# A change to a kernel

A Trainium2 kernel in Tile. Each change is traced through the code before it is run; then its result is given, and at the end why.

## The kernel

This version passes the check below.

~~~python
import math
from contextlib import ExitStack
import concourse.bass as bass
import concourse.tile as tile
from concourse import mybir
from concourse.masks import make_identity
from concourse._compat import with_exitstack
F32 = mybir.dt.float32
I32 = mybir.dt.int32
F32R = mybir.dt.float32r
AF = mybir.ActivationFunctionType
ALU = mybir.AluOpType
AX = mybir.AxisListType
P = 128
H = 16
HD = 8
G = 4
SL = H // G
W = 32
NEG = -1e30
LN_EPS = 1e-5
RMS_EPS = 1e-6
TOPK_EPS = 1e-9
LOOPS = 2
TOP_K = 2
@with_exitstack
def kernel_body(
    ctx: ExitStack,
    tc: tile.TileContext,
    x: bass.AP,
    a0_wq: bass.AP,
    a0_wk: bass.AP,
    a0_wv: bass.AP,
    f0_gate: bass.AP,
    f0_up: bass.AP,
    f0_down: bass.AP,
    a1_wq: bass.AP,
    a1_wk: bass.AP,
    a1_wv: bass.AP,
    a1_gq: bass.AP,
    a1_bq: bass.AP,
    a1_gk: bass.AP,
    a1_bk: bass.AP,
    a1_wo: bass.AP,
    a1_bo: bass.AP,
    f1_norm: bass.AP,
    f1_router: bass.AP,
    f1_w1: bass.AP,
    f1_w3: bass.AP,
    f1_w2: bass.AP,
    out: bass.AP,
):
    nc = tc.nc
    B, S, D = x.shape
    NT = S // P
    HID = f0_gate.shape[0]
    NHC = HID // P
    E, _, F = f1_w1.shape
    NFC = F // P
    assert D == P and S == 512 and NT == 4 and NFC == 2
    const = ctx.enter_context(tc.tile_pool(name="const", bufs=1))
    wpool = ctx.enter_context(tc.tile_pool(name="wpool", bufs=1))
    pads = ctx.enter_context(tc.tile_pool(name="pads", bufs=1))
    xs = ctx.enter_context(tc.tile_pool(name="xs", bufs=2))
    work = ctx.enter_context(tc.tile_pool(name="work", bufs=2))
    small = ctx.enter_context(tc.tile_pool(name="small", bufs=2))
    ps_w = ctx.enter_context(tc.tile_pool(name="ps_w", bufs=3, space=bass.MemoryType.PSUM))
    ps_a = ctx.enter_context(tc.tile_pool(name="ps_a", bufs=2, space=bass.MemoryType.PSUM))
    def wide(name):
        return ps_w.tile([P, 2, 512], F32, tag="wide", name=name)
    def acc_tile(name):
        return ps_a.tile([P, 512], F32, tag="acc", name=name)
    ident = const.tile([P, P], F32, name="ident")
    make_identity(nc, ident)
    mhalf = const.tile([P, NT], F32, name="mhalf")
    nc.gpsimd.memset(mhalf, -0.5)
    ones_r = const.tile([P, P], F32R, name="ones_r")
    nc.gpsimd.memset(ones_r.bitcast(F32), 1.0)
    maskw = const.tile([P, S], F32, name="maskw")
    nc.gpsimd.memset(maskw, 0.0)
    nc.gpsimd.affine_select(
        out=maskw[:, S - P : S], in_=maskw[:, S - P : S], pattern=[[-1, P]],
        compare_op=ALU.is_ge, fill=NEG, base=0, channel_multiplier=1,
    )
    before = const.tile([P, E, E], F32, name="before")
    nc.gpsimd.memset(before, 1.0)
    nc.gpsimd.affine_select(
        out=before, in_=before, pattern=[[1, E], [-1, E]],
        compare_op=ALU.is_gt, fill=0.0, base=0, channel_multiplier=0,
    )
    def load_x(b):
        xt = xs.tile([P, NT, D], F32, tag="x0", name=f"x0_{b}")
        nc.sync.dma_start(xt, x[b].rearrange("(t p) d -> p t d", p=P))
        return xt
    next_x = load_x(0)
    def row(src, n, name):
        t = const.tile([P, n], F32, name=name)
        nc.scalar.dma_start(t, src.unsqueeze(0).to_broadcast([P, n]))
        return t
    def transposed(dst, blocks):
        for i in range(0, len(blocks), 4):
            part = blocks[i : i + 4]
            pt = wide("pt_w")
            for j, blk in enumerate(part):
                nc.tensor.transpose(pt[:, 0, j * P : (j + 1) * P], blk, ident)
            nc.vector.tensor_copy(dst[:, i * P : (i + len(part)) * P], pt[:, 0, : len(part) * P])
    def attn_weights(ws, name):
        raw = work.tile([P, len(ws), D], F32, tag="e", name=f"raw_{name}", bufs=4)
        for i, w in enumerate(ws):
            (nc.sync, nc.scalar)[i % 2].dma_start(raw[:, i, :], w)
        t = wpool.tile([P, len(ws) * D], F32, name=f"wT_{name}")
        transposed(t, [raw[:, i, :] for i in range(len(ws))])
        return t
    w0T = attn_weights([a0_wq, a0_wk, a0_wv], "a0")
    def int_weights(w, nblk, name):
        raw = work.tile([P, nblk, P], I32, tag="qkn", name=f"rawi_{name}", bufs=1)
        nc.sync.dma_start(raw, w)
        fl = work.tile([P, nblk, P], F32, tag="sq", name=f"rawf_{name}", bufs=1)
        nc.vector.tensor_copy(fl, raw)
        nc.vector.tensor_scalar(fl, fl, 1.0 / 127.0, None, ALU.mult)
        t = wpool.tile([P, nblk * P], F32, name=f"wT_{name}")
        transposed(t, [fl[:, i, :] for i in range(nblk)])
        return t
    wgT = int_weights(f0_gate.rearrange("(c p) d -> p c d", p=P), NHC, "gate")
    wuT = int_weights(f0_up.rearrange("(c p) d -> p c d", p=P), NHC, "up")
    wdT = int_weights(f0_down.rearrange("d (c h) -> d c h", h=P), NHC, "down")
    w1T = attn_weights([a1_wq, a1_wk, a1_wv, a1_wo], "a1")
    w1_heads = w1T[:, : 2 * D].rearrange("p (h d) -> p h d", d=HD)
    w1_mean = small.tile([P, 2 * H], F32, tag="wmean", name="w1_mean", bufs=1)
    nc.vector.tensor_reduce(w1_mean, w1_heads, AX.X, ALU.add)
    nc.vector.scalar_tensor_tensor(
        w1_heads, w1_mean.unsqueeze(2).to_broadcast([P, 2 * H, HD]), -1.0 / HD, w1_heads, ALU.mult, ALU.add
    )
    bo_r = row(a1_bo, D, "bo_r")
    norm_r = row(f1_norm, D, "norm_r")
    gains = const.tile([P, 2, H, HD], F32, name="gains")
    shifts = const.tile([P, 2, H, HD], F32, name="shifts")
    for i, (g, b) in enumerate(((a1_gq, a1_bq), (a1_gk, a1_bk))):
        for dst, src in ((gains, g), (shifts, b)):
            r = row(src, HD, f"row_{src.name if hasattr(src, 'name') else ''}{i}_{dst is gains}")
            nc.vector.tensor_copy(dst[:, i], r.unsqueeze(1).to_broadcast([P, H, HD]))
    router_sb = wpool.tile([P, E], F32, name="router_sb")
    nc.scalar.dma_start(router_sb, f1_router)
    w1_sb = wpool.tile([P, E, F], F32, name="w1_sb")
    w3_sb = wpool.tile([P, E, F], F32, name="w3_sb")
    w2_sb = wpool.tile([P, E, NFC, D], F32, name="w2_sb")
    nc.sync.dma_start(w1_sb, f1_w1.rearrange("e d f -> d e f"))
    nc.scalar.dma_start(w3_sb, f1_w3.rearrange("e d f -> d e f"))
    nc.sync.dma_start(w2_sb.rearrange("p e c d -> p (e c) d"), f1_w2.rearrange("e (c p) d -> p (e c) d", p=P))
    mps = [pads.tile([P, NT * G, W], F32, name=f"mpad{k}") for k in range(2)]
    for t in mps:
        nc.gpsimd.memset(t, 0.0)
    qkv_pads = []
    for i in range(2):
        qk = pads.tile([P, 2, NT, H, W], F32, name=f"qk{i}")
        vp = pads.tile([P, NT, H, W], F32, name=f"vpad{i}")
        nc.gpsimd.memset(vp, 0.0)
        nc.gpsimd.memset(vp.rearrange("p t h w -> p (t h) w")[:, :, HD : HD + 1], 1.0)
        qkv_pads.append((qk, vp))
    def rsqrt(dst, src, n):
        nc.gpsimd.tensor_tensor(dst, src, mhalf[:, :n], ALU.pow)
    def layernorm(src, name, tag="xn", bufs=2):
        st = small.tile([P, NT, 6], F32, tag="st", name=f"st_{name}")
        mv = small.tile([P, NT, 2], F32, tag="mv", name=f"mv_{name}")
        for t in range(NT):
            nc.vector.bn_stats(st[:, t, :], src[:, t, :])
        for t in range(NT):
            nc.vector.bn_aggr(mv[:, t, :], st[:, t, :])
        rs = small.tile([P, NT], F32, tag="rs", name=f"rs_{name}")
        nc.gpsimd.tensor_scalar(rs, mv[:, :, 1], LN_EPS, None, ALU.add)
        rsqrt(rs, rs, NT)
        xn = work.tile([P, NT, D], F32, tag=tag, name=f"{tag}_{name}", bufs=bufs)
        for t in range(NT):
            nc.vector.tensor_scalar(
                xn[:, t, :], src[:, t, :], mv[:, t, 0:1], rs[:, t : t + 1], ALU.subtract, ALU.mult
            )
        return xn
    def feature_major(src, name, tag="xT"):
        pt = wide(f"pt_{name}")
        for t in range(NT):
            nc.tensor.transpose(pt[:, 0, t * P : (t + 1) * P], src[:, t, :], ident)
        xT = work.tile([P, S], F32, tag=tag, name=f"{tag}_{name}")
        nc.scalar.copy(xT, pt[:, 0, :])
        return xT
    def project(xT, wT, name):
        qk, v = wide(f"pj_{name}"), acc_tile(f"pv_{name}")
        for t in range(NT):
            for i, dst in enumerate((qk[:, 0], qk[:, 1], v)):
                nc.tensor.matmul(
                    dst[:, t * P : (t + 1) * P], xT[:, t * P : (t + 1) * P], wT[:, i * D : (i + 1) * D],
                    start=True, stop=True,
                )
        return qk, v
    def put_v(v, vp):
        nc.scalar.copy(
            vp.rearrange("p t h w -> p (t h) w")[:, :, :HD], v.rearrange("p (r d) -> p r d", d=HD)
        )
    def put_halves(src, qk):
        rows = qk.rearrange("p i t h (a w) -> p i (t h) a w", a=2)
        q = src[0].unsqueeze(2).to_broadcast([P, NT * H * HD, 2])
        nc.scalar.copy(rows[:, 0, :, 0, :].bitcast(F32R), q)
        nc.vector.tensor_tensor(rows[:, 0, :, 1, :].bitcast(F32R), q, rows[:, 0, :, 0, :], ALU.subtract)
        k = src[1].rearrange("p (r d) -> p r d", d=HD).unsqueeze(2).to_broadcast([P, NT * H, 2, HD])
        parts = qk[:, 1].rearrange("p t h (a d c) -> p (t h a) d c", a=2, c=2)
        nc.scalar.copy(parts[:, :, :, 0].bitcast(F32R), k)
        nc.vector.tensor_tensor(parts[:, :, :, 1].bitcast(F32R), k, parts[:, :, :, 0], ALU.subtract)
    def rsqrt_newton(y, x, n, name):
        t = small.tile([P, n], F32, tag="nwt", name=f"nwt_{name}")
        nc.vector.tensor_scalar(t.bitcast(I32), x.bitcast(I32), 1, None, ALU.logical_shift_right)
        nc.vector.tensor_scalar(y.bitcast(I32), t.bitcast(I32), -1.0, float(0x5F3759DF), ALU.mult, ALU.add)
        for _ in range(3):
            nc.vector.scalar_tensor_tensor(t, x, -0.5, y, ALU.mult, ALU.mult)
            nc.vector.tensor_tensor(t, t, y, ALU.mult)
            nc.vector.scalar_tensor_tensor(y, t, 1.5, y, ALU.add, ALU.mult)
    def put_qk_normed(pj, qk, name):
        n = 2 * NT * H
        src = pj.rearrange("p i (r d) -> p (i r) d", d=HD)
        sq = work.tile([P, n, HD], F32, tag="sq", name=f"sq_{name}", bufs=1)
        nc.scalar.activation(sq, src, AF.Square)
        var = small.tile([P, n], F32, tag="lnv", name=f"lnv_{name}")
        nc.vector.tensor_reduce(var, sq, AX.X, ALU.add)
        nc.vector.tensor_scalar(var, var, 1.0 / HD, LN_EPS, ALU.mult, ALU.add)
        rs = small.tile([P, n], F32, tag="lnr", name=f"lnr_{name}")
        rsqrt_newton(rs, var, n, name)
        rows = work.tile([P, n, HD], F32, tag="qkn", name=f"qkn_{name}", bufs=1)
        nc.vector.tensor_tensor(rows, src, rs.unsqueeze(2).to_broadcast([P, n, HD]), ALU.mult)
        by_token = rows.rearrange("p (i t h) d -> p i t (h d)", i=2, t=NT)
        for i in range(2):
            for vec, op in ((gains, ALU.mult), (shifts, ALU.add)):
                v = vec[:, i].rearrange("p h d -> p (h d)").unsqueeze(1).to_broadcast([P, NT, D])
                nc.gpsimd.tensor_tensor(by_token[:, i], by_token[:, i], v, op)
        flat = rows.rearrange("p (i r) d -> p i (r d)", i=2)
        put_halves((flat[:, 0], flat[:, 1]), qk)
    def attention(qk, vp, o, causal, scale, name):
        def first(s, state):
            pt = wide(f"pqk_{name}_{s}")
            for i in range(2):
                for t in range(NT):
                    src = qk[:, i, t, s * G : (s + 1) * G].rearrange("p g w -> p (g w)")
                    nc.tensor.transpose(pt[:, i, t * P : (t + 1) * P], src, ident)
            qkT = work.tile([P, 2, S], F32R, tag="qkT", name=f"qkT_{name}_{s}")
            nc.scalar.copy(qkT, pt)
            yield
            mx = small.tile([P, NT, G], F32, tag="mx", name=f"mx_{name}_{s}")
            for t in range(NT):
                n = (t + 1) * P if causal else S
                for gp in range(G // 2):
                    sc = wide(f"s1_{name}_{s}_{t}_{gp}")
                    for j in range(2):
                        r = (2 * gp + j) * W
                        nc.tensor.matmul(
                            sc[:, j, :n], qkT[r : r + W, 0, t * P : (t + 1) * P], qkT[r : r + W, 1, :n],
                            start=True, stop=True,
                        )
                    if not causal:
                        nc.vector.tensor_reduce(mx[:, t, 2 * gp : 2 * gp + 2], sc, AX.X, ALU.max)
                    else:
                        for j in range(2):
                            junk = work.tile([P, S], F32, tag="junk", name=f"junk_{name}_{s}_{t}_{gp}_{j}", bufs=1)
                            nc.vector.tensor_tensor_reduce(
                                out=junk[:, :n], in0=sc[:, j, :n], in1=maskw[:, S - n :],
                                scale=1.0, scalar=-3.0e38, op0=ALU.add, op1=ALU.max,
                                accum_out=mx[:, t, 2 * gp + j : 2 * gp + j + 1],
                            )
                    yield
            mp = mps[s % 2]
            mxf = mx.rearrange("p t g -> p (t g)")
            nc.vector.tensor_scalar(mp[:, :, 0].bitcast(F32R), mxf, -1.0, None, ALU.mult)
            nc.vector.scalar_tensor_tensor(
                mp[:, :, 1].bitcast(F32R), mxf, -1.0, mp[:, :, 0], ALU.mult, ALU.subtract
            )
            pm = wide(f"pm_{name}_{s}")
            for t in range(NT):
                nc.tensor.transpose(
                    pm[:, 0, t * P : (t + 1) * P],
                    mp[:, t * G : (t + 1) * G, :].rearrange("p g w -> p (g w)"), ident,
                )
            qmT = work.tile([P, S], F32R, tag="qmT", name=f"qmT_{name}_{s}")
            nc.scalar.copy(qmT, pm[:, 0, :])
            state[s] = (qkT, qmT)
            yield
        def second(s, state):
            qkT, qmT = state.pop(s)
            acc = acc_tile(f"acc_{name}_{s}")
            for c in range(NT):
                q0 = c * P if causal else 0
                es = [None, None]
                for gp in (1, 0):
                    sc = wide(f"s2_{name}_{s}_{c}_{gp}")
                    for j in range(2):
                        r = (2 * gp + j) * W
                        nc.tensor.matmul(
                            sc[:, j, q0:], qkT[r : r + W, 1, c * P : (c + 1) * P], qkT[r : r + W, 0, q0:],
                            start=True, stop=False,
                        )
                    for j in range(2):
                        r = (2 * gp + j) * W
                        nc.tensor.matmul(
                            sc[:, j, q0:], ones_r[r : r + 2, :], qmT[r : r + 2, q0:], start=False, stop=True
                        )
                    e = work.tile([P, 2, S], F32, tag="e", name=f"e_{name}_{s}_{c}_{gp}", bufs=4)
                    nc.scalar.activation(e[:, :, q0:], sc[:, :, q0:], AF.Exp, scale=scale)
                    if causal:
                        nc.gpsimd.affine_select(
                            out=e[:, :, q0 : q0 + P], in_=e[:, :, q0 : q0 + P], pattern=[[0, 2], [1, P]],
                            compare_op=ALU.is_ge, fill=0.0, base=0, channel_multiplier=-1,
                        )
                    es[gp] = e
                    yield
                for g in range(G):
                    nc.tensor.matmul(
                        acc[g * W : (g + 1) * W, q0:], vp[:, c, s * G + g, :], es[g // 2][:, g % 2, q0:],
                        start=(c == 0), stop=(c == NT - 1),
                    )
                yield
            oT = work.tile([P, S], F32, tag="oT", name=f"oT_{name}_{s}")
            nc.scalar.copy(oT, acc)
            po = wide(f"po_{name}_{s}")
            for t in range(NT):
                nc.tensor.transpose(po[:, 0, t * P : (t + 1) * P], oT[:, t * P : (t + 1) * P], ident)
            heads = po[:, 0, :].rearrange("p (t g w) -> p (t g) w", g=G, w=W)
            rden = small.tile([P, NT * G], F32, tag="rden", name=f"rden_{name}_{s}")
            nc.vector.reciprocal(rden, heads[:, :, HD])
            nc.vector.tensor_tensor(
                o[:, :, s * G * HD : (s + 1) * G * HD].rearrange("p t (g d) -> p t g d", d=HD),
                heads[:, :, :HD].rearrange("p (t g) d -> p t g d", g=G),
                rden.rearrange("p (t g) -> p t g", g=G).unsqueeze(3).to_broadcast([P, NT, G, HD]),
                ALU.mult,
            )
            yield
        state = {}
        for s in range(SL + 1):
            live = []
            if s < SL:
                live.append(first(s, state))
            if s > 0:
                live.append(second(s - 1, state))
            while live:
                for g in list(live):
                    try:
                        next(g)
                        yield
                    except StopIteration:
                        live.remove(g)
    def front(b, xt, result):
        qk, vp = qkv_pads[0]
        xn = layernorm(xt, f"a{b}")
        xT = feature_major(xn, f"a{b}")
        yield
        pj, pv = project(xT, w0T, f"a{b}")
        put_halves((pj[:, 0], pj[:, 1]), qk)
        put_v(pv, vp)
        yield
        o = work.tile([P, NT, D], F32, tag="o", name=f"o_a{b}")
        yield from attention(qk, vp, o, False, 1.0 / math.sqrt(D), f"a{b}")
        x1 = xs.tile([P, NT, D], F32, tag="x1", name=f"x1_{b}")
        nc.gpsimd.tensor_tensor(x1, xt, o, ALU.add)
        xn = layernorm(x1, f"f{b}")
        xT = feature_major(xn, f"f{b}")
        yield
        hT = work.tile([P, NHC, S], F32, tag="hT", name=f"hT_{b}", bufs=1)
        for c in range(NHC):
            gu = wide(f"gu_{b}_{c}")
            nc.tensor.matmul(gu[:, 0, :], wgT[:, c * P : (c + 1) * P], xT, start=True, stop=True)
            nc.tensor.matmul(gu[:, 1, :], wuT[:, c * P : (c + 1) * P], xT, start=True, stop=True)
            th = work.tile([P, S], F32, tag="th", name=f"th_{b}_{c}")
            nc.scalar.activation(th, gu[:, 0, :], AF.Tanh, scale=0.5)
            nc.vector.scalar_tensor_tensor(th, th, 1.0, gu[:, 0, :], ALU.add, ALU.mult)
            nc.vector.tensor_tensor(hT[:, c, :], th, gu[:, 1, :], ALU.mult)
            yield
        po = acc_tile(f"fo_{b}")
        for t in range(NT):
            for c in range(NHC):
                nc.tensor.matmul(
                    po[:, t * P : (t + 1) * P], hT[:, c, t * P : (t + 1) * P], wdT[:, c * P : (c + 1) * P],
                    start=(c == 0), stop=(c == NHC - 1),
                )
        x2 = xs.tile([P, NT, D], F32, tag="x2", name=f"x2_{b}")
        nc.vector.scalar_tensor_tensor(
            x2.rearrange("p t d -> p (t d)"), po, 0.5, x1.rearrange("p t d -> p (t d)"), ALU.mult, ALU.add
        )
        yield
        qk, vp = qkv_pads[1]
        xn = layernorm(x2, f"c{b}")
        xT = feature_major(xn, f"c{b}")
        yield
        pj, pv = project(xT, w1T, f"c{b}")
        put_v(pv, vp)
        put_qk_normed(pj, qk, f"c{b}")
        yield
        o = work.tile([P, NT, D], F32, tag="o", name=f"o_c{b}")
        yield from attention(qk, vp, o, True, 1.0, f"c{b}")
        x2b = work.tile([P, NT, D], F32, tag="x2b", name=f"x2b_{b}", bufs=1)
        nc.gpsimd.tensor_tensor(x2b, x2, bo_r.unsqueeze(1).to_broadcast([P, NT, D]), ALU.add)
        oT = feature_major(o, f"o{b}")
        po = acc_tile(f"ao_{b}")
        for t in range(NT):
            nc.tensor.matmul(
                po[:, t * P : (t + 1) * P], oT[:, t * P : (t + 1) * P], w1T[:, 3 * D : 4 * D], start=True, stop=True
            )
        x3 = xs.tile([P, NT, D], F32, tag="x3", name=f"x3_{b}")
        nc.vector.tensor_tensor(
            x3.rearrange("p t d -> p (t d)"), po, x2b.rearrange("p t d -> p (t d)"), ALU.add
        )
        result.append(x3)
        yield
    def route(zT, name):
        n = NT * E
        pl = wide(f"pl_{name}")
        for t in range(NT):
            nc.tensor.matmul(
                pl[:, 0, t * E : (t + 1) * E], zT[:, t * P : (t + 1) * P], router_sb, start=True, stop=True
            )
        logits = pl[:, 0, :n].rearrange("p (t e) -> p t e", e=E)
        stat = small.tile([P, NT], F32, tag="stat", name=f"stat_{name}")
        nc.vector.tensor_reduce(stat, logits, AX.X, ALU.max)
        sc = small.tile([P, NT, E], F32, tag="score", name=f"score_{name}")
        nc.vector.tensor_tensor(sc, logits, stat.unsqueeze(2).to_broadcast([P, NT, E]), ALU.subtract)
        nc.scalar.activation(sc, sc, AF.Exp)
        tot = small.tile([P, NT], F32, tag="tot", name=f"tot_{name}")
        nc.vector.tensor_reduce(tot, sc, AX.X, ALU.add)
        nc.vector.reciprocal(tot, tot)
        nc.vector.tensor_tensor(sc, sc, tot.unsqueeze(2).to_broadcast([P, NT, E]), ALU.mult)
        mine = sc.unsqueeze(3).to_broadcast([P, NT, E, E])
        other = sc.unsqueeze(2).to_broadcast([P, NT, E, E])
        gt = small.tile([P, NT, E, E], F32, tag="gt", name=f"gt_{name}")
        eq = small.tile([P, NT, E, E], F32, tag="eq", name=f"eq_{name}")
        nc.vector.tensor_tensor(gt, other, mine, ALU.is_gt)
        nc.vector.tensor_tensor(eq, other, mine, ALU.is_equal)
        eqf = eq.rearrange("p t e j -> p t (e j)")
        nc.vector.tensor_tensor(
            eqf, eqf, before.rearrange("p e j -> p (e j)").unsqueeze(1).to_broadcast([P, NT, E * E]), ALU.mult
        )
        nc.vector.tensor_tensor(gt, gt, eq, ALU.add)
        rank = small.tile([P, NT, E], F32, tag="rank", name=f"rank_{name}")
        nc.vector.tensor_reduce(rank, gt, AX.X, ALU.add)
        cw = small.tile([P, NT, E], F32, tag="cw", name=f"cw_{name}")
        nc.vector.scalar_tensor_tensor(cw, rank, TOP_K - 0.5, sc, ALU.is_lt, ALU.mult)
        top = small.tile([P, NT], F32, tag="top", name=f"top_{name}")
        nc.vector.tensor_reduce(top, cw, AX.X, ALU.add)
        nc.vector.tensor_scalar(top, top, TOPK_EPS, None, ALU.add)
        nc.vector.reciprocal(top, top)
        nc.vector.scalar_tensor_tensor(
            cw, cw, 0.5, top.unsqueeze(2).to_broadcast([P, NT, E]), ALU.mult, ALU.mult
        )
        return cw
    def experts(b, x3):
        z = layernorm(x3, f"m{b}", tag="z0", bufs=1)
        yield
        for loop in range(LOOPS):
            name = f"m{b}_{loop}"
            ss = small.tile([P, NT], F32, tag="ss", name=f"ss_{name}")
            sq = work.tile([P, D], F32, tag="zsq", name=f"zsq_{name}", bufs=1)
            for t in range(NT):
                nc.scalar.activation(sq, z[:, t, :], AF.Square, accum_out=ss[:, t : t + 1])
            nc.gpsimd.tensor_scalar(ss, ss, 1.0 / D, RMS_EPS, ALU.mult, ALU.add)
            rsqrt(ss, ss, NT)
            zn = work.tile([P, NT, D], F32, tag="zn", name=f"zn_{name}")
            for t in range(NT):
                nc.vector.scalar_tensor_tensor(
                    zn[:, t, :], z[:, t, :], ss[:, t : t + 1], norm_r, ALU.mult, ALU.mult
                )
            zT = feature_major(zn, name, tag="zT")
            yield
            cw = route(zT, name)
            yield
            znew = xs.tile([P, NT, D], F32, tag="z", name=f"z_{name}")
            def down(e, h):
                po = acc_tile(f"eo_{name}_{e}")
                for t in range(NT):
                    for c in range(NFC):
                        nc.tensor.matmul(
                            po[:, t * P : (t + 1) * P], h[:, c, t * P : (t + 1) * P], w2_sb[:, e, c, :],
                            start=(c == 0), stop=(c == NFC - 1),
                        )
                base = z if e == 0 else znew
                for t in range(NT):
                    nc.vector.scalar_tensor_tensor(
                        znew[:, t, :], po[:, t * P : (t + 1) * P], cw[:, t, e : e + 1], base[:, t, :],
                        ALU.mult, ALU.add,
                    )
            pending = None
            for e in range(E):
                pg = wide(f"pg_{name}_{e}")
                pu = wide(f"pu_{name}_{e}")
                for w_sb, pt in ((w1_sb, pg), (w3_sb, pu)):
                    for c in range(NFC):
                        nc.tensor.matmul(
                            pt[:, c, :], w_sb[:, e, c * P : (c + 1) * P], zT, start=True, stop=True
                        )
                h = work.tile([P, NFC, S], F32, tag="h", name=f"h_{name}_{e}", bufs=3)
                nc.scalar.activation(h, pg, AF.Tanh, scale=0.5)
                nc.vector.scalar_tensor_tensor(h, h, 1.0, pg, ALU.add, ALU.mult)
                nc.vector.tensor_tensor(h, h, pu, ALU.mult)
                if pending is not None:
                    down(*pending)
                pending = (e, h)
                yield
            down(*pending)
            z = znew
            yield
        res = work.tile([P, NT, D], F32, tag="zn", name=f"res_{b}")
        nc.gpsimd.tensor_tensor(res, x3, z, ALU.add)
        nc.sync.dma_start(out[b].rearrange("(t p) d -> p t d", p=P), res)
    def advance(steps):
        return next(steps, "ended") != "ended"
    FRONT_STEPS, EXPERT_STEPS = 200, LOOPS * (E + 3) + 1
    back = iter(())
    for b in range(B):
        xt = next_x
        if b + 1 < B:
            next_x = load_x(b + 1)
        result = []
        n = done = 0
        for _ in front(b, xt, result):
            n += 1
            while done * FRONT_STEPS < n * EXPERT_STEPS and advance(back):
                done += 1
        while advance(back):
            pass
        back = experts(b, result[0])
    while advance(back):
        pass
_INS = [
    "L0_attn_x", "L0_attn_Wq", "L0_attn_Wk", "L0_attn_Wv",
    "L0_ffn_w_gate", "L0_ffn_w_up", "L0_ffn_w_down",
    "L1_attn_Wq", "L1_attn_Wk", "L1_attn_Wv", "L1_attn_gq", "L1_attn_bq", "L1_attn_gk", "L1_attn_bk",
    "L1_attn_Wo", "L1_attn_bo",
    "L1_ffn_norm_w", "L1_ffn_router_w", "L1_ffn_w1", "L1_ffn_w3", "L1_ffn_w2",
]
def kernel(**inputs):
    import numpy as _np
    import concourse.bacc as _bacc
    import concourse.tile as _tile
    from concourse import mybir as _mybir
    from concourse.bass_utils import run_bass_kernel_spmd as _run
    nc = _bacc.Bacc("TRN2", target_bir_lowering=False, num_devices=1)
    arrays, args = {}, []
    for name in _INS:
        a = _np.ascontiguousarray(inputs[name])
        arrays[f"in_{name}_dram"] = a
        args.append(nc.dram_tensor(f"in_{name}_dram", a.shape, _mybir.dt.from_np(a.dtype), kind="ExternalInput").ap())
    shape = tuple(inputs["L0_attn_x"].shape)
    args.append(nc.dram_tensor("out_0_dram", shape, _mybir.dt.float32, kind="ExternalOutput").ap())
    with _tile.TileContext(nc) as tc:
        kernel_body(tc, *args)
    r = _run(nc, [arrays], core_ids=[0])
    return r.results[0]["out_0_dram"]
~~~

## The check

Each version is built for the chip and then run in the instruction-level simulator with its race detector on. The run must end, and the outputs must be finite and agree with the reference within bounds. A version can fail by a data race, a semaphore race, a deadlock, NaN or inf, wrong values, a read of memory that it has not written, or a refusal by the build. The simulator fills memory that was never written with NaN and refuses most reads of bytes that still belong to an earlier tile. Tile gives a tile its slot at its first write; tiles of one tag take their slots in the order in which the code first writes them, while other ready work may be reordered; a deadlock over slots is found when the kernel is built.

## Change 1, to the kernel above

~~~diff
--- before.py
+++ after.py
@@ -16,8 +16,9 @@
 HD = 8
 G = 4
 SL = H // G
+PAIRS = ((0, 1), (2, 3))
 W = 32
-NEG = -1e30
+NEG = -(2.0 ** 100)
 LN_EPS = 1e-5
 RMS_EPS = 1e-6
 TOPK_EPS = 1e-9
@@ -76,18 +77,19 @@
     nc.gpsimd.memset(mhalf, -0.5)
     ones_r = const.tile([P, P], F32R, name="ones_r")
     nc.gpsimd.memset(ones_r.bitcast(F32), 1.0)
-    maskw = const.tile([P, S], F32, name="maskw")
-    nc.gpsimd.memset(maskw, 0.0)
+    ident_r = const.tile([P, P], F32R, name="ident_r")
+    nc.vector.tensor_copy(ident_r, ident)
+    later_f = work.tile([P, P], F32, tag="xT", name="later_f")
+    nc.gpsimd.memset(later_f, 0.0)
     nc.gpsimd.affine_select(
-        out=maskw[:, S - P : S], in_=maskw[:, S - P : S], pattern=[[-1, P]],
+        out=later_f, in_=later_f, pattern=[[-1, P]],
         compare_op=ALU.is_ge, fill=NEG, base=0, channel_multiplier=1,
     )
-    before = const.tile([P, E, E], F32, name="before")
-    nc.gpsimd.memset(before, 1.0)
-    nc.gpsimd.affine_select(
-        out=before, in_=before, pattern=[[1, E], [-1, E]],
-        compare_op=ALU.is_gt, fill=0.0, base=0, channel_multiplier=0,
-    )
+    later = const.tile([P, P], F32R, name="later")
+    nc.vector.tensor_copy(later, later_f)
+    order = const.tile([P, E], F32, name="order")
+    for e in range(E):
+        nc.gpsimd.memset(order[:, e : e + 1], float(E - e))
     def load_x(b):
         xt = xs.tile([P, NT, D], F32, tag="x0", name=f"x0_{b}")
         nc.sync.dma_start(xt, x[b].rearrange("(t p) d -> p t d", p=P))
@@ -105,7 +107,7 @@
                 nc.tensor.transpose(pt[:, 0, j * P : (j + 1) * P], blk, ident)
             nc.vector.tensor_copy(dst[:, i * P : (i + len(part)) * P], pt[:, 0, : len(part) * P])
     def attn_weights(ws, name):
-        raw = work.tile([P, len(ws), D], F32, tag="e", name=f"raw_{name}", bufs=4)
+        raw = work.tile([P, len(ws), D], F32, tag="e_a", name=f"raw_{name}", bufs=3)
         for i, w in enumerate(ws):
             (nc.sync, nc.scalar)[i % 2].dma_start(raw[:, i, :], w)
         t = wpool.tile([P, len(ws) * D], F32, name=f"wT_{name}")
@@ -113,9 +115,9 @@
         return t
     w0T = attn_weights([a0_wq, a0_wk, a0_wv], "a0")
     def int_weights(w, nblk, name):
-        raw = work.tile([P, nblk, P], I32, tag="qkn", name=f"rawi_{name}", bufs=1)
+        raw = work.tile([P, nblk, P], I32, tag="e_c", name=f"rawi_{name}", bufs=3)
         nc.sync.dma_start(raw, w)
-        fl = work.tile([P, nblk, P], F32, tag="sq", name=f"rawf_{name}", bufs=1)
+        fl = work.tile([P, nblk, P], F32, tag="e_c", name=f"rawf_{name}", bufs=3)
         nc.vector.tensor_copy(fl, raw)
         nc.vector.tensor_scalar(fl, fl, 1.0 / 127.0, None, ALU.mult)
         t = wpool.tile([P, nblk * P], F32, name=f"wT_{name}")
@@ -175,15 +177,15 @@
                 xn[:, t, :], src[:, t, :], mv[:, t, 0:1], rs[:, t : t + 1], ALU.subtract, ALU.mult
             )
         return xn
-    def feature_major(src, name, tag="xT"):
+    def feature_major(src, name, tag="xT", bufs=2):
         pt = wide(f"pt_{name}")
         for t in range(NT):
             nc.tensor.transpose(pt[:, 0, t * P : (t + 1) * P], src[:, t, :], ident)
-        xT = work.tile([P, S], F32, tag=tag, name=f"{tag}_{name}")
+        xT = work.tile([P, S], F32, tag=tag, name=f"{tag}_{name}", bufs=bufs)
         nc.scalar.copy(xT, pt[:, 0, :])
         return xT
     def project(xT, wT, name):
-        qk, v = wide(f"pj_{name}"), acc_tile(f"pv_{name}")
+        qk, v = wide(f"pj_{name}"), wide(f"pv_{name}")[:, 0]
         for t in range(NT):
             for i, dst in enumerate((qk[:, 0], qk[:, 1], v)):
                 nc.tensor.matmul(
@@ -215,14 +217,14 @@
     def put_qk_normed(pj, qk, name):
         n = 2 * NT * H
         src = pj.rearrange("p i (r d) -> p (i r) d", d=HD)
-        sq = work.tile([P, n, HD], F32, tag="sq", name=f"sq_{name}", bufs=1)
+        both = work.tile([P, 2, n, HD], F32, tag="big", name=f"both_{name}", bufs=1)
+        sq, rows = both[:, 0], both[:, 1]
         nc.scalar.activation(sq, src, AF.Square)
         var = small.tile([P, n], F32, tag="lnv", name=f"lnv_{name}")
         nc.vector.tensor_reduce(var, sq, AX.X, ALU.add)
         nc.vector.tensor_scalar(var, var, 1.0 / HD, LN_EPS, ALU.mult, ALU.add)
         rs = small.tile([P, n], F32, tag="lnr", name=f"lnr_{name}")
         rsqrt_newton(rs, var, n, name)
-        rows = work.tile([P, n, HD], F32, tag="qkn", name=f"qkn_{name}", bufs=1)
         nc.vector.tensor_tensor(rows, src, rs.unsqueeze(2).to_broadcast([P, n, HD]), ALU.mult)
         by_token = rows.rearrange("p (i t h) d -> p i t (h d)", i=2, t=NT)
         for i in range(2):
@@ -231,39 +233,31 @@
                 nc.gpsimd.tensor_tensor(by_token[:, i], by_token[:, i], v, op)
         flat = rows.rearrange("p (i r) d -> p i (r d)", i=2)
         put_halves((flat[:, 0], flat[:, 1]), qk)
-    def attention(qk, vp, o, causal, scale, name):
+    def attention(qk, vp, mp, o, causal, scale, stream, name):
         def first(s, state):
             pt = wide(f"pqk_{name}_{s}")
             for i in range(2):
                 for t in range(NT):
                     src = qk[:, i, t, s * G : (s + 1) * G].rearrange("p g w -> p (g w)")
                     nc.tensor.transpose(pt[:, i, t * P : (t + 1) * P], src, ident)
-            qkT = work.tile([P, 2, S], F32R, tag="qkT", name=f"qkT_{name}_{s}")
+            qkT = work.tile([P, 2, S], F32R, tag=f"qkT_{stream}", name=f"qkT_{name}_{s}")
             nc.scalar.copy(qkT, pt)
             yield
-            mx = small.tile([P, NT, G], F32, tag="mx", name=f"mx_{name}_{s}")
+            mx = small.tile([P, NT, G], F32, tag=f"mx_{stream}", name=f"mx_{name}_{s}")
             for t in range(NT):
                 n = (t + 1) * P if causal else S
-                for gp in range(G // 2):
-                    sc = wide(f"s1_{name}_{s}_{t}_{gp}")
-                    for j in range(2):
-                        r = (2 * gp + j) * W
+                for hs in PAIRS:
+                    sc = wide(f"s1_{name}_{s}_{t}_{hs[0]}")[:, :, :n]
+                    for j, g in enumerate(hs):
                         nc.tensor.matmul(
-                            sc[:, j, :n], qkT[r : r + W, 0, t * P : (t + 1) * P], qkT[r : r + W, 1, :n],
-                            start=True, stop=True,
+                            sc[:, j, :], qkT[g * W : (g + 1) * W, 0, t * P : (t + 1) * P],
+                            qkT[g * W : (g + 1) * W, 1, :n], start=True, stop=not causal,
                         )
-                    if not causal:
-                        nc.vector.tensor_reduce(mx[:, t, 2 * gp : 2 * gp + 2], sc, AX.X, ALU.max)
-                    else:
-                        for j in range(2):
-                            junk = work.tile([P, S], F32, tag="junk", name=f"junk_{name}_{s}_{t}_{gp}_{j}", bufs=1)
-                            nc.vector.tensor_tensor_reduce(
-                                out=junk[:, :n], in0=sc[:, j, :n], in1=maskw[:, S - n :],
-                                scale=1.0, scalar=-3.0e38, op0=ALU.add, op1=ALU.max,
-                                accum_out=mx[:, t, 2 * gp + j : 2 * gp + j + 1],
-                            )
+                    if causal:
+                        for j in range(len(hs)):
+                            nc.tensor.matmul(sc[:, j, n - P :], ident_r, later, start=False, stop=True)
+                    nc.vector.tensor_reduce(mx[:, t, hs[0] : hs[-1] + 1], sc, AX.X, ALU.max)
                     yield
-            mp = mps[s % 2]
             mxf = mx.rearrange("p t g -> p (t g)")
             nc.vector.tensor_scalar(mp[:, :, 0].bitcast(F32R), mxf, -1.0, None, ALU.mult)
             nc.vector.scalar_tensor_tensor(
@@ -275,7 +269,7 @@
                     pm[:, 0, t * P : (t + 1) * P],
                     mp[:, t * G : (t + 1) * G, :].rearrange("p g w -> p (g w)"), ident,
                 )
-            qmT = work.tile([P, S], F32R, tag="qmT", name=f"qmT_{name}_{s}")
+            qmT = work.tile([P, S], F32R, tag=f"qmT_{stream}", name=f"qmT_{name}_{s}")
             nc.scalar.copy(qmT, pm[:, 0, :])
             state[s] = (qkT, qmT)
             yield
@@ -284,42 +278,44 @@
             acc = acc_tile(f"acc_{name}_{s}")
             for c in range(NT):
                 q0 = c * P if causal else 0
-                es = [None, None]
-                for gp in (1, 0):
-                    sc = wide(f"s2_{name}_{s}_{c}_{gp}")
-                    for j in range(2):
-                        r = (2 * gp + j) * W
+                n = S - q0
+                es = {}
+                for hs in PAIRS:
+                    sc = wide(f"s2_{name}_{s}_{c}_{hs[0]}")[:, :, :n]
+                    for j, g in enumerate(hs):
                         nc.tensor.matmul(
-                            sc[:, j, q0:], qkT[r : r + W, 1, c * P : (c + 1) * P], qkT[r : r + W, 0, q0:],
-                            start=True, stop=False,
+                            sc[:, j, :], qkT[g * W : (g + 1) * W, 1, c * P : (c + 1) * P],
+                            qkT[g * W : (g + 1) * W, 0, q0:], start=True, stop=False,
                         )
-                    for j in range(2):
-                        r = (2 * gp + j) * W
+                    for j, g in enumerate(hs):
                         nc.tensor.matmul(
-                            sc[:, j, q0:], ones_r[r : r + 2, :], qmT[r : r + 2, q0:], start=False, stop=True
+                            sc[:, j, :], ones_r[g * W : g * W + 2, :], qmT[g * W : g * W + 2, q0:],
+                            start=False, stop=True,
                         )
-                    e = work.tile([P, 2, S], F32, tag="e", name=f"e_{name}_{s}_{c}_{gp}", bufs=4)
-                    nc.scalar.activation(e[:, :, q0:], sc[:, :, q0:], AF.Exp, scale=scale)
+                    e = work.tile([P, 2, S], F32, tag=f"e_{stream}", name=f"e_{name}_{s}_{c}_{hs[0]}", bufs=3)
+                    e = e[:, :, :n]
+                    nc.scalar.activation(e, sc, AF.Exp, scale=scale)
                     if causal:
                         nc.gpsimd.affine_select(
-                            out=e[:, :, q0 : q0 + P], in_=e[:, :, q0 : q0 + P], pattern=[[0, 2], [1, P]],
+                            out=e[:, :, :P], in_=e[:, :, :P], pattern=[[0, len(hs)], [1, P]],
                             compare_op=ALU.is_ge, fill=0.0, base=0, channel_multiplier=-1,
                         )
-                    es[gp] = e
+                    for j, g in enumerate(hs):
+                        es[g] = e[:, j, :]
                     yield
                 for g in range(G):
                     nc.tensor.matmul(
-                        acc[g * W : (g + 1) * W, q0:], vp[:, c, s * G + g, :], es[g // 2][:, g % 2, q0:],
+                        acc[g * W : (g + 1) * W, q0:], vp[:, c, s * G + g, :], es[g],
                         start=(c == 0), stop=(c == NT - 1),
                     )
                 yield
-            oT = work.tile([P, S], F32, tag="oT", name=f"oT_{name}_{s}")
+            oT = work.tile([P, S], F32, tag=f"oT_{stream}", name=f"oT_{name}_{s}", bufs=1)
             nc.scalar.copy(oT, acc)
             po = wide(f"po_{name}_{s}")
             for t in range(NT):
                 nc.tensor.transpose(po[:, 0, t * P : (t + 1) * P], oT[:, t * P : (t + 1) * P], ident)
             heads = po[:, 0, :].rearrange("p (t g w) -> p (t g) w", g=G, w=W)
-            rden = small.tile([P, NT * G], F32, tag="rden", name=f"rden_{name}_{s}")
+            rden = small.tile([P, NT * G], F32, tag=f"rden_{stream}", name=f"rden_{name}_{s}")
             nc.vector.reciprocal(rden, heads[:, :, HD])
             nc.vector.tensor_tensor(
                 o[:, :, s * G * HD : (s + 1) * G * HD].rearrange("p t (g d) -> p t g d", d=HD),
@@ -351,14 +347,14 @@
         put_halves((pj[:, 0], pj[:, 1]), qk)
         put_v(pv, vp)
         yield
-        o = work.tile([P, NT, D], F32, tag="o", name=f"o_a{b}")
-        yield from attention(qk, vp, o, False, 1.0 / math.sqrt(D), f"a{b}")
-        x1 = xs.tile([P, NT, D], F32, tag="x1", name=f"x1_{b}")
+        o = work.tile([P, NT, D], F32, tag="o_a", name=f"o_a{b}", bufs=1)
+        yield from attention(qk, vp, mps[0], o, False, 1.0 / math.sqrt(D), "a", f"a{b}")
+        x1 = xs.tile([P, NT, D], F32, tag="x1", name=f"x1_{b}", bufs=1)
         nc.gpsimd.tensor_tensor(x1, xt, o, ALU.add)
         xn = layernorm(x1, f"f{b}")
         xT = feature_major(xn, f"f{b}")
         yield
-        hT = work.tile([P, NHC, S], F32, tag="hT", name=f"hT_{b}", bufs=1)
+        hT = work.tile([P, 4, S], F32, tag="big", name=f"hT_{b}", bufs=1)
         for c in range(NHC):
             gu = wide(f"gu_{b}_{c}")
             nc.tensor.matmul(gu[:, 0, :], wgT[:, c * P : (c + 1) * P], xT, start=True, stop=True)
@@ -368,7 +364,7 @@
             nc.vector.scalar_tensor_tensor(th, th, 1.0, gu[:, 0, :], ALU.add, ALU.mult)
             nc.vector.tensor_tensor(hT[:, c, :], th, gu[:, 1, :], ALU.mult)
             yield
-        po = acc_tile(f"fo_{b}")
+        po = wide(f"fo_{b}")[:, 0]
         for t in range(NT):
             for c in range(NHC):
                 nc.tensor.matmul(
@@ -379,7 +375,9 @@
         nc.vector.scalar_tensor_tensor(
             x2.rearrange("p t d -> p (t d)"), po, 0.5, x1.rearrange("p t d -> p (t d)"), ALU.mult, ALU.add
         )
-        yield
+        result.append(x2)
+        yield
+    def middle(b, x2, result):
         qk, vp = qkv_pads[1]
         xn = layernorm(x2, f"c{b}")
         xT = feature_major(xn, f"c{b}")
@@ -388,12 +386,12 @@
         put_v(pv, vp)
         put_qk_normed(pj, qk, f"c{b}")
         yield
-        o = work.tile([P, NT, D], F32, tag="o", name=f"o_c{b}")
-        yield from attention(qk, vp, o, True, 1.0, f"c{b}")
+        o = work.tile([P, NT, D], F32, tag="o_c", name=f"o_c{b}", bufs=1)
+        yield from attention(qk, vp, mps[1], o, True, 1.0, "c", f"c{b}")
         x2b = work.tile([P, NT, D], F32, tag="x2b", name=f"x2b_{b}", bufs=1)
         nc.gpsimd.tensor_tensor(x2b, x2, bo_r.unsqueeze(1).to_broadcast([P, NT, D]), ALU.add)
         oT = feature_major(o, f"o{b}")
-        po = acc_tile(f"ao_{b}")
+        po = wide(f"ao_{b}")[:, 0]
         for t in range(NT):
             nc.tensor.matmul(
                 po[:, t * P : (t + 1) * P], oT[:, t * P : (t + 1) * P], w1T[:, 3 * D : 4 * D], start=True, stop=True
@@ -421,21 +419,22 @@
         nc.vector.tensor_reduce(tot, sc, AX.X, ALU.add)
         nc.vector.reciprocal(tot, tot)
         nc.vector.tensor_tensor(sc, sc, tot.unsqueeze(2).to_broadcast([P, NT, E]), ALU.mult)
-        mine = sc.unsqueeze(3).to_broadcast([P, NT, E, E])
-        other = sc.unsqueeze(2).to_broadcast([P, NT, E, E])
-        gt = small.tile([P, NT, E, E], F32, tag="gt", name=f"gt_{name}")
-        eq = small.tile([P, NT, E, E], F32, tag="eq", name=f"eq_{name}")
-        nc.vector.tensor_tensor(gt, other, mine, ALU.is_gt)
-        nc.vector.tensor_tensor(eq, other, mine, ALU.is_equal)
-        eqf = eq.rearrange("p t e j -> p t (e j)")
-        nc.vector.tensor_tensor(
-            eqf, eqf, before.rearrange("p e j -> p (e j)").unsqueeze(1).to_broadcast([P, NT, E * E]), ALU.mult
-        )
-        nc.vector.tensor_tensor(gt, gt, eq, ALU.add)
-        rank = small.tile([P, NT, E], F32, tag="rank", name=f"rank_{name}")
-        nc.vector.tensor_reduce(rank, gt, AX.X, ALU.add)
         cw = small.tile([P, NT, E], F32, tag="cw", name=f"cw_{name}")
-        nc.vector.scalar_tensor_tensor(cw, rank, TOP_K - 0.5, sc, ALU.is_lt, ALU.mult)
+        rest, sel = sc, None
+        for k in range(TOP_K):
+            key = small.tile([P, NT, E], F32, tag="key", name=f"key_{name}_{k}")
+            nc.vector.tensor_reduce(stat, rest, AX.X, ALU.max)
+            nc.vector.tensor_tensor(key, rest, stat.unsqueeze(2).to_broadcast([P, NT, E]), ALU.is_equal)
+            nc.vector.tensor_tensor(key, key, order.unsqueeze(1).to_broadcast([P, NT, E]), ALU.mult)
+            nc.vector.tensor_reduce(stat, key, AX.X, ALU.max)
+            nc.vector.tensor_tensor(key, key, stat.unsqueeze(2).to_broadcast([P, NT, E]), ALU.is_equal)
+            if k == 0:
+                rest = small.tile([P, NT, E], F32, tag="rest", name=f"rest_{name}")
+                nc.vector.scalar_tensor_tensor(rest, key, -2.0, sc, ALU.mult, ALU.add)
+                sel = key
+            else:
+                nc.vector.tensor_tensor(key, key, sel, ALU.add)
+                nc.vector.tensor_tensor(cw, key, sc, ALU.mult)
         top = small.tile([P, NT], F32, tag="top", name=f"top_{name}")
         nc.vector.tensor_reduce(top, cw, AX.X, ALU.add)
         nc.vector.tensor_scalar(top, top, TOPK_EPS, None, ALU.add)
@@ -460,13 +459,13 @@
                 nc.vector.scalar_tensor_tensor(
                     zn[:, t, :], z[:, t, :], ss[:, t : t + 1], norm_r, ALU.mult, ALU.mult
                 )
-            zT = feature_major(zn, name, tag="zT")
+            zT = feature_major(zn, name, tag="zT", bufs=1)
             yield
             cw = route(zT, name)
             yield
             znew = xs.tile([P, NT, D], F32, tag="z", name=f"z_{name}")
             def down(e, h):
-                po = acc_tile(f"eo_{name}_{e}")
+                po = wide(f"eo_{name}_{e}")[:, 0]
                 for t in range(NT):
                     for c in range(NFC):
                         nc.tensor.matmul(
@@ -481,46 +480,47 @@
                     )
             pending = None
             for e in range(E):
-                pg = wide(f"pg_{name}_{e}")
-                pu = wide(f"pu_{name}_{e}")
-                for w_sb, pt in ((w1_sb, pg), (w3_sb, pu)):
-                    for c in range(NFC):
-                        nc.tensor.matmul(
-                            pt[:, c, :], w_sb[:, e, c * P : (c + 1) * P], zT, start=True, stop=True
-                        )
-                h = work.tile([P, NFC, S], F32, tag="h", name=f"h_{name}_{e}", bufs=3)
-                nc.scalar.activation(h, pg, AF.Tanh, scale=0.5)
-                nc.vector.scalar_tensor_tensor(h, h, 1.0, pg, ALU.add, ALU.mult)
-                nc.vector.tensor_tensor(h, h, pu, ALU.mult)
+                h = work.tile([P, NFC, S], F32, tag="h", name=f"h_{name}_{e}")
+                for c in range(NFC):
+                    gu = wide(f"pg_{name}_{e}_{c}")
+                    for i, w_sb in enumerate((w1_sb, w3_sb)):
+                        nc.tensor.matmul(gu[:, i, :], w_sb[:, e, c * P : (c + 1) * P], zT, start=True, stop=True)
+                    nc.scalar.activation(h[:, c, :], gu[:, 0, :], AF.Tanh, scale=0.5)
+                    nc.vector.scalar_tensor_tensor(h[:, c, :], h[:, c, :], 1.0, gu[:, 0, :], ALU.add, ALU.mult)
+                    nc.vector.tensor_tensor(h[:, c, :], h[:, c, :], gu[:, 1, :], ALU.mult)
+                    yield
                 if pending is not None:
                     down(*pending)
+                    yield
                 pending = (e, h)
-                yield
             down(*pending)
             z = znew
             yield
         res = work.tile([P, NT, D], F32, tag="zn", name=f"res_{b}")
         nc.gpsimd.tensor_tensor(res, x3, z, ALU.add)
         nc.sync.dma_start(out[b].rearrange("(t p) d -> p t d", p=P), res)
-    def advance(steps):
-        return next(steps, "ended") != "ended"
-    FRONT_STEPS, EXPERT_STEPS = 200, LOOPS * (E + 3) + 1
-    back = iter(())
-    for b in range(B):
-        xt = next_x
-        if b + 1 < B:
-            next_x = load_x(b + 1)
-        result = []
-        n = done = 0
-        for _ in front(b, xt, result):
-            n += 1
-            while done * FRONT_STEPS < n * EXPERT_STEPS and advance(back):
-                done += 1
-        while advance(back):
-            pass
-        back = experts(b, result[0])
-    while advance(back):
-        pass
+    FRONT, MIDDLE, BACK = 99, 83, LOOPS * (3 * E + 3) + 2
+    def beside(stages):
+        done = [0.0] * len(stages)
+        live = list(range(len(stages)))
+        while live:
+            i = min(live, key=lambda k: done[k])
+            if next(stages[i][0], "ended") == "ended":
+                live.remove(i)
+            done[i] += 1.0 / stages[i][1]
+    x2s, x3s = {}, {}
+    for b in range(B + 2):
+        stages = []
+        if b < B:
+            xt = next_x
+            if b + 1 < B:
+                next_x = load_x(b + 1)
+            stages.append((front(b, xt, x2s.setdefault(b, [])), FRONT))
+        if 0 <= b - 1 < B:
+            stages.append((middle(b - 1, x2s.pop(b - 1)[0], x3s.setdefault(b - 1, [])), MIDDLE))
+        if 0 <= b - 2 < B:
+            stages.append((experts(b - 2, x3s.pop(b - 2)[0]), BACK))
+        beside(stages)
 _INS = [
     "L0_attn_x", "L0_attn_Wq", "L0_attn_Wk", "L0_attn_Wv",
     "L0_ffn_w_gate", "L0_ffn_w_up", "L0_ffn_w_down",
~~~

### Trace

1. The hunks, in order:
   - Constants: `PAIRS` added, `NEG` becomes -2^100.
   - Setup: `maskw` and `before` go; `ident_r`, `later_f` (tag `xT`), `later` and `order` come.
   - Weight staging moves to tags `e_a` and `e_c`, bufs 3.
   - `feature_major` gains `bufs`; `project` takes V from `wide(...)[:, 0]`.
   - `put_qk_normed` uses one `big` tile for `sq` and `rows`.
   - `attention` gets `mp` and `stream`, per-stream tags, a causal mask by matmul, and `e`/`sc` packed from column 0.
   - `front` is split into `front` and `middle`; `hT` goes to `big`; `x1` has bufs 1; `fo`, `ao`, `eo` move to `wide`.
   - `route` selects by repeated max.
   - `experts` works one chunk `c` per step, `h` has 2 slots, `zT` has 1.
   - `beside` runs up to three generators per round.

2. Mask orientation. `later_f` keeps 0 where p - k >= 0, else NEG. `matmul(sc[:, j, n - P :], ident_r, later, start=False, stop=True)` gives ident.T @ later, so row q, column k receives NEG for k > q. In `first`, the stationary operand is the query slice, so the partition is the query and the columns are keys. For t=0, n=128, columns 0:128; for t=2, n=384, columns 256:384; for t=3, columns 384:512. Each is the diagonal block. The product is 1.0 times a power of two, so reduced mantissa costs nothing, and 0 times -2^100 is zero. Each row keeps its diagonal score, so the max is finite.

3. Does the accumulation add correctly? With j=0 and j=1, `sc[:, j, :]` lies in separate 2 KiB banks. Order: start in bank 0, start in bank 1, then one start=False in each. By the Trainium skill's PSUM page, a start clears the bits of its own bank only, and a later write without it adds where the bit is set. The first n columns of that bank were just set, so n-P:n accumulates. Columns below n-P never see `stop=True`; the same page says `last_mm` acts as 0x0, so on the chip a read of them is sound. The two writes to one bank use a 32-row tile and then all 128 rows; these share row groups, so they are not two disjoint row tiles running side by side, and Tile orders the reducing VectorE after both.

4. Operands. `ident_r` and `later` are F32R tiles written by VectorE `tensor_copy` before use. `later_f` is written by memset and `affine_select` on GpSimd in SBUF. All legal, all bytes written. `order[:, e]` is set for every e.

5. Second pass. With c=3, q0=384, n=128: `sc[:, :, :128]` takes queries 384:512, the bias matmul covers the same 128 columns, exp writes `e[:, :, :128]`, `affine_select` zeroes query < key in the first P columns, and `acc[..., 384:]` takes a 128-column `es[g]`. With c=0 all 512 columns start; later c accumulate. Shapes agree, and no unwritten part of `e` is read.

6. PSUM slots. `wide` is 2 banks by 3, `acc` 1 bank by 2: 8 banks. Is any `wide` tile held over a yield? `pt`, `sc`, `pm`, `po`, `gu`, `pl`, `eo`, `fo`, `ao` are each consumed before the step yields. `pj` and `pv` coexist in a step: 2 of 3. `acc` is held over yields, but only by `second`, one per stream, and there are two streams; `acc` s+1 of a stream is written after its `scalar.copy(oT, acc)`. At most two live. So no slot wait on code later than itself.

7. SBUF tags across the interleaved streams.
   - `e_a`/`e_c`: two live per c, freed by the four acc matmuls before the next c; 3 slots. Setup: rawi/fl for gate, up, down, six tiles in turn, each raw freed by its `tensor_copy`.
   - `qkT_*`, `qmT_*`: s-1 in `second` and s in `first`; 2 slots.
   - `mp`: stream a owns `mps[0]`, c owns `mps[1]`; rewriting it at s+1 follows the transposes of s, which Tile tracks.
   - `xT`: `front` holds the f tile over the NHC steps while `middle` may write c or o; two slots, and o is consumed in its step.
   - `big`: could `hT` and `both` cross? `both` is written and read wholly in about the third step of `middle`; `hT` begins near step 90 of `front`. `min(done)` keeps the paces proportional, so `both` of b-1 precedes `hT` of b in each round.
   - `h`: e=1 is written while pending e=0 lives; `down` frees e=0 before e=2. Two suffice.

8. Rounds. Round 0: front 0. Round 1: front 1 and middle 0. Round 2: front 2, middle 1, experts 0. Last, round B+1: experts B-1. `x2_b` is written at the end of round b, read in b+1, while `x2_{b+1}` takes slot 2. `x3_b` is read at the end of round b+2 while `x3_{b+1}` arrives; two slots. `x0`: b and b+1 live; two. `x1` is consumed inside its round. The `result` lists are filled before `pop(...)[0]`, since `beside` runs each generator to its end.

9. Routing. k=0: `key` is the equality with the max, times E-e, then equality with that maximum: one-hot on the lowest tied index, as the old `before` gave. `rest = -2*key + sc`; probabilities are at most 1, so the chosen one falls to at most -1 and the others stay exact. k=1 gives the second; `key + sel` times `sc` fills `cw`. `sel` and the second `key` hold the two `key` slots. The in-place reuse of `stat` is ordered by Tile.

10. `put_qk_normed`: n = 2*4*16 = 128, so `both` is 2*128*8*4 = 8192 bytes, equal to `hT` at 4*512*4. `hT[:, c, :]` needs NHC <= 4; HID is not printed, so this is not settled by the lines.

11. Space. Growth: e +8, qkT +8, qmT +4 KiB. Saved: qkn and sq 8, junk 2, h 4, zT 2, x1 2, masks about 1, plus `gt`/`eq`. With NHC=4 the net is about +1 KiB before subtracting `gt`/`eq`. Since E and HID are not printed, the total cannot be formed; growth is small.

12. Forecast: every traced line closes. The riskiest new access is the causal reduction over `sc` whose low columns end on `stop=False`; step 3 closes it for the chip through bit behaviour and Tile's ordering. The remaining doubts are NHC and the space total. The version should pass.

Verdict before the run: it passes the check (chance of passing: 82 in 100).

### Result

The version passed the check.

## Why change 1 passed

A near version failed with a data race:

~~~text
PsumBankConflict: PSUM bank conflict (core 0): PE WRITE(s1_c0_0_0_0_1002) and the earlier PE WRITE(s1_c0_0_0_0_1002) both use PSUM bank 2, partitions 0-31, and nothing orders them: the earlier instruction is PE instruction #425 and engine PE is only synchronized with PE instructions through #423. PSUM collision: two Tensor Engine matmuls from different row tiles (stationary operands at SBUF partitions 0 and 32, tiling mode 32x128) write the same PSUM bank quadrant (partitions 0-127 and 0-127) without ordering. The PE array runs different row tiles of one tiling mode concurrently; on trn2 this is NRT error 1004 (PSUM_COLLISION) at 4 or more fp32 columns per matmul and silently wrong sums at 1 [cut]
~~~

From that version to this one:

~~~diff
--- before.py
+++ after.py
@@ -17,4 +17,5 @@
 G = 4
 SL = H // G
+PAIRS = ((0, 1), (2, 3))
 W = 32
 NEG = -(2.0 ** 100)
@@ -234,8 +235,4 @@
         put_halves((flat[:, 0], flat[:, 1]), qk)
     def attention(qk, vp, mp, o, causal, scale, stream, name):
-        def heads_of(n):
-            return [(0, 1, 2, 3)] if n <= 256 else [(0, 1), (2, 3)]
-        def slots(t, hs, n):
-            return t.rearrange("p b (h n) -> p (b h) n", n=256)[:, :, :n] if len(hs) == 4 else t[:, :, :n]
         def first(s, state):
             pt = wide(f"pqk_{name}_{s}")
@@ -250,6 +247,6 @@
             for t in range(NT):
                 n = (t + 1) * P if causal else S
-                for hs in heads_of(n):
-                    sc = slots(wide(f"s1_{name}_{s}_{t}_{hs[0]}"), hs, n)
+                for hs in PAIRS:
+                    sc = wide(f"s1_{name}_{s}_{t}_{hs[0]}")[:, :, :n]
                     for j, g in enumerate(hs):
                         nc.tensor.matmul(
@@ -284,6 +281,6 @@
                 n = S - q0
                 es = {}
-                for hs in heads_of(n):
-                    sc = slots(wide(f"s2_{name}_{s}_{c}_{hs[0]}"), hs, n)
+                for hs in PAIRS:
+                    sc = wide(f"s2_{name}_{s}_{c}_{hs[0]}")[:, :, :n]
                     for j, g in enumerate(hs):
                         nc.tensor.matmul(
@@ -297,5 +294,5 @@
                         )
                     e = work.tile([P, 2, S], F32, tag=f"e_{stream}", name=f"e_{name}_{s}_{c}_{hs[0]}", bufs=3)
-                    e = slots(e, hs, n)
+                    e = e[:, :, :n]
                     nc.scalar.activation(e, sc, AF.Exp, scale=scale)
                     if causal:
~~~

The easiest place to break is the pair of score matmuls in `first` and `second`. Their stationary operands, `qkT[g * W : (g + 1) * W, ...]`, start at partitions 0, 32, 64 and 96, so they are different row tiles, and no semaphore orders them. The skill's PSUM page states that different row tiles cannot access one bank at once.

What keeps them apart is `for hs in PAIRS` with `wide(...)[:, :, :n]`. The tile is `[P, 2, 512]` F32, so `sc[:, j, :]` gives each head of a pair its own 2 KiB bank. The bias matmul uses rows `g * W : g * W + 2`, the same row tile as its head. The mask matmul uses all 128 rows.

The near version put four heads in one tile when n <= 256. `slots` splits each bank into two 256-column halves, so heads 0 and 1 shared a bank. The message names `s1_c0_0_0_0`, where t=0 and n=128, with operands at partitions 0 and 32 in bank 2: these two heads.

By the PSUM page's zero-region rule, head 1's `start=True` there would also clear head 0's bits, so the next `start=False` on head 0 would overwrite its scores; not run. One head per bank removes both faults.

On a chip. No chip run of this version is shown, and a pass in the simulator leaves that open.

The trace in hindsight. The forecast was right. Step 3 decided it: "lies in separate 2 KiB banks". It used that for the accumulation bits and examined row tiles only for the mask, and step 5 did not test the row tiles of `second`; the same split closes both.

Step 7 is false in "about the third step of `middle`": `both` is written and read in the second call. It is also off in "near step 90": two yields, 92 attention yields and one more precede `hT`, so it starts in call 96. The order it drew still holds.

The doubts left in steps 10 and 11, NHC and space, rested on unprinted sizes; the build accepted both.

To carry over. When a change packs or splits matmul outputs whose stationary operands start at different 32-partition rows, compute the bank of each output; two row tiles of one tiling mode must not share a bank quadrant unordered, and a second `start=True` in that bank, on the same 32-partition quadrants, clears the first group's bits.
